# A change to a kernel

A Trainium2 kernel in Tile for eight cores. Each change is traced through the code before it is run; then its result is given, and at the end why.

## The inputs

From the reference program:

~~~python
kernel_name = 'mk_perceiver_d1_seqx_r2_46bd22'
~~~

The reference program's inputs, by name, type and shape, before any split over the cores:

~~~text
x: bfloat16 [16, 64, 2048]
ctx_4096: bfloat16 [16, 1601, 2048]
L0_xattn_conv_w: bfloat16 [1, 2, 7]
L0_xattn_bn_gamma: bfloat16 [1]
L0_xattn_bn_beta: bfloat16 [1]
L0_attn_wq: bfloat16 [2048, 2048]
L0_attn_wk: bfloat16 [2048, 512]
L0_attn_wv: bfloat16 [2048, 512]
L0_attn_wo: bfloat16 [2048, 2048]
L0_ffn_gate_w: bfloat16 [8, 2048]
L0_ffn_base_w: bfloat16 [2048, 2048]
L0_ffn_base_b: bfloat16 [2048]
L0_ffn_lora_A: bfloat16 [8, 16, 2048]
L0_ffn_lora_B: bfloat16 [8, 2048, 16]
~~~

## The kernel

This version passes the check below. Lines that stand in the diff are not repeated here, as marked.

~~~python
import numpy as np
from concourse import bass, mybir
BF = mybir.dt.bfloat16
F32 = mybir.dt.float32
I32 = mybir.dt.int32
U32 = mybir.dt.uint32
U8 = mybir.dt.uint8
ALU = mybir.AluOpType
ACT = mybir.ActivationFunctionType
AX = mybir.AxisListType
CORES = ("core_a", "core_b", "hbm")
GROUPS = [list(range(8))]
# ... lines 13 to 19 stand in the diff
        "ctx_4096": (CORES, None, None),
        "L0_ffn_base_w": (CORES, None),
        "L0_ffn_lora_B": (None, CORES, None),
    }
def _tables():
    p = np.arange(128)
    t = (p % 64).astype(np.float64)
    freqs = 1.0 / 10000.0 ** (np.arange(0, 64, 2, dtype=np.float64) / 64)
    ang = t[:, None] * freqs[None, :]
    cos, sin = np.cos(ang), np.sin(ang)
    key = np.arange(64)
    causal = np.where(key[None, :] > (p % 64)[:, None], -1e30, 0.0)
    dup0 = (p[:, None] == (p % 64)[None, :]).astype(np.float64)
    dup1 = (p[:, None] == 64 + (p % 64)[None, :]).astype(np.float64)
    blk = np.stack([p < 64, p >= 64], axis=1).astype(np.float64)
    cols = [cos, -sin, sin, np.tile(causal, (1, 8)), dup0, dup1, blk]
    return np.concatenate(cols, axis=1).astype(np.float32)
TAB = dict(cos=0, nsin=32, sin=64, causal=96, dup0=608, dup1=736, blk=864)
TABW = 866
def kernel(tc, ins, outs):
    nc = tc.nc
# ... lines 41 to 50 stand in the diff
    last = mpool.tile([2, D], BF, name="last", tag="c4b")
    nc.sync.dma_start(out=last[:], in_=ctx[:, 1600, :])
# ... lines 53 to 62 stand in the diff
                            pattern=[[-1, 128]], channel_multiplier=1)
    ident = perm.tile([128, 128], BF, name="ident")
    nc.gpsimd.tensor_copy(ident[:], identf[:])
    tabd = nc.inline_tensor(_tables())
    tab = perm.tile([128, TABW], BF, name="tab")
    nc.gpsimd.dma_start(out=tab[:], in_=tabd[:])
# ... lines 69 to 74 stand in the diff
    nc.gpsimd.memset(ones_d[:], 1.0 / 2048.0)
    ones1 = perm.tile([1, 128], BF, name="ones1")
    nc.gpsimd.memset(ones1[:], 1.0)
    onesc = perm.tile([128, 1], BF, name="onesc")
    nc.gpsimd.memset(onesc[:], 1.0 / 2048.0)
    epst = perm.tile([128, 1], F32, name="epst")
    nc.gpsimd.memset(epst[:], 1e-5)
    mhalf = perm.tile([128, 2], F32, name="mhalf")
    nc.gpsimd.memset(mhalf[:], -0.5)
    convw = perm.tile([128, 14], F32, name="convw")
    nc.gpsimd.dma_start(out=convw[:], in_=ins["L0_xattn_conv_w"][:, :, :].rearrange("o i k -> o (i k)").to_broadcast([128, 14]))
# ... lines 86 to 97 stand in the diff
            if k == 0:
                nc.gpsimd.tensor_scalar(band[c][:], J[:, 0:384], w, None, ALU.mult)
# ... lines 100 to 242 stand in the diff
        for (sl, off) in ((slice(0, 16), 2), (slice(1, 17), 1), (slice(2, 18), 0)):
            nc.tensor.matmul(pz[:], band[c][:, off * 128:(off + 1) * 128], F[:, c::2, :, sl], start=(n == 0), stop=(n == 5))
            n += 1
    z = mpool.tile([128, 2, 32], F32, name="z")
    nc.vector.tensor_copy(z[:], pz[:].rearrange("p s b a -> p s (b a)"))
    st = mpool.tile([128, 2, 6], F32, name="zst")
    zmv = mpool.tile([128, 2, 2], F32, name="zmv")
    for s in range(2):
        nc.vector.bn_stats(st[:, s, :], z[:, s, :])
        nc.vector.bn_aggr(zmv[:, s, :], st[:, s, :])
    zall = mpool.tile([128, 8, 4], F32, name="zall")
    with tc.collective(replica_groups=GROUPS, shared_outs=[zall[:]], sems=1) as cc:
        (recv,) = cc.sems
        inc = cc.remote_dma_broadcast_einops(zall[:], zmv[:].rearrange("p s t -> p (s t)"), remote_sem=recv, repeat="R p f -> S p R f")
        cc.wait_inc(recv, 16, acquire=[zall[:]])
    zv = zall[:].rearrange("p r (s t) -> p r s t", s=2)
    pm = psA.tile([128, 8, 2], F32, name="pm", tag="tp", bufs=2)
    nc.tensor.matmul(pm[:], ones_bn[:], zv[:, :, :, 0], start=True, stop=True)
    mu = mpool.tile([128, 2], F32, name="mu")
    nc.vector.reduce_sum(mu[:], pm[:].rearrange("p r s -> p s r"), axis=AX.X)
    dv = mpool.tile([128, 8, 2], F32, name="dv")
    nc.vector.tensor_tensor(dv[:], zv[:, :, :, 0], mu[:, None, :].to_broadcast([128, 8, 2]), ALU.subtract)
    nc.vector.tensor_tensor(dv[:], dv[:], dv[:], ALU.mult)
    nc.vector.tensor_tensor(dv[:], dv[:], zv[:, :, :, 1], ALU.add)
    pm2 = psA.tile([128, 8, 2], F32, name="pm2", tag="tp", bufs=2)
    nc.tensor.matmul(pm2[:], ones_bn[:], dv[:], start=True, stop=True)
    var = mpool.tile([128, 2], F32, name="var")
    nc.vector.reduce_sum(var[:], pm2[:].rearrange("p r s -> p s r"), axis=AX.X)
    nc.vector.tensor_scalar(var[:], var[:], 1e-5, None, ALU.add)
    rz = mpool.tile([128, 2], F32, name="rz")
    nc.gpsimd.tensor_tensor(rz[:], var[:], mhalf[:], ALU.pow)
    nc.vector.tensor_scalar(rz[:], rz[:], bng[:, 0:1], None, ALU.mult)
    u = mpool.tile([128, 2, 32], F32, name="u")
    for s in range(2):
        nc.vector.tensor_scalar(u[:, s, :], z[:, s, :], mu[:, s:s + 1], rz[:, s:s + 1], ALU.subtract, ALU.mult)
    nc.vector.tensor_scalar(u[:], u[:], bng[:, 1:2], 0.0, ALU.add, ALU.max)
    A = mpool.tile([128, 2, 2, 16], BF, name="A")
    eu = mpool.tile([128, 64], F32, name="eu")
    nc.scalar.activation(eu[:], u[:].rearrange("p s f -> p (s f)"), ACT.Exp, scale=-1.0)
    nc.vector.tensor_scalar(eu[:], eu[:], 1.0, None, ALU.add)
    nc.vector.reciprocal(eu[:], eu[:])
# ... lines 284 to 308 stand in the diff
    r2 = perm.tile([128, 3], F32, name="r2")
    nc.vector.tensor_scalar(r2[:, 2:3], pv[:], 1e-5, None, ALU.add)
    nc.gpsimd.tensor_tensor(r2[:, 0:1], r2[:, 2:3], mhalf[:, 0:1], ALU.pow)
# ... lines 312 to 327 stand in the diff
    def proj(key, perm_cols):
        ps = psB.tile([128, 512], F32, name="mm", tag="mm", bufs=4)
        for kt in range(NLT):
            rhs = wt[key][:, kt, :]
            if perm_cols:
                rhs = rhs.rearrange("p (h i t) -> p h t i", h=8, t=2)
            nc.tensor.matmul(ps[:], y1T[:, kt, :], rhs, start=(kt == 0), stop=(kt == NLT - 1))
        return ps
    def rope(ps, scale, outs_):
        qs = spool.tile([128, 8, 2, 32], BF, name="qs", bufs=2)
        nc.scalar.activation(qs[:].rearrange("p h t i -> p (h t i)"), ps[:], ACT.Copy, scale=scale)
        ta = spool.tile([128, 8, 2, 32], BF, name="ta", bufs=2)
        tb = spool.tile([128, 8, 2, 32], BF, name="tb", bufs=2)
        nc.vector.tensor_tensor(ta[:].rearrange("p h t i -> p (h t) i"), qs[:].rearrange("p h t i -> p (h t) i"), cosb[:, None, :].to_broadcast([128, 16, 32]), ALU.mult)
        nc.vector.tensor_tensor(tb[:, :, 0, :], qs[:, :, 1, :], nsb[:, None, :].to_broadcast([128, 8, 32]), ALU.mult)
        nc.vector.tensor_tensor(tb[:, :, 1, :], qs[:, :, 0, :], sb_[:, None, :].to_broadcast([128, 8, 32]), ALU.mult)
        for o in outs_:
            nc.vector.tensor_tensor(o, ta[:].rearrange("p h t i -> p h (t i)"), tb[:].rearrange("p h t i -> p h (t i)"), ALU.add)
    pk = proj("k", True)
    kd = spool.tile([128, 8, 2, 64], BF, name="kd")
    rope(pk, r2[:, 0:1], [kd[:, :, 0, :], kd[:, :, 1, :]])
    kT = spool.tile([128, 8, 2, 2, 64], BF, name="kT")
    nc.gpsimd.memset(kT[:], 0.0)
    ptk = psB.tile([128, 8, 128], BF, name="ptk", tag="tp", bufs=2)
    for g in range(8):
        nc.tensor.transpose(ptk[:, g, :], kd[:, g].rearrange("p a d -> p (a d)"), ident[:])
    for h2 in range(2):
        hp = slice(h2 * 64, h2 * 64 + 64)
        nc.vector.tensor_copy(kT[hp, :, :, h2, :], ptk[hp].rearrange("p g (b k) -> p g b k", b=2))
    pvv = proj("v", False)
    vs = spool.tile([128, 512], BF, name="vs")
    nc.scalar.activation(vs[:], pvv[:], ACT.Copy, scale=r2[:, 0:1])
    vd = []
    for b in range(2):
        pd = psB.tile([128, 512], F32, name="pd", tag="mm", bufs=4)
        nc.tensor.matmul(pd[:], tab[:, TAB[f"dup{b}"]:TAB[f"dup{b}"] + 128], vs[:], start=True, stop=True)
        t = spool.tile([128, 8, 2, 64], BF, name=f"vd{b}")
        nc.gpsimd.memset(t[:], 0.0)
        for h2 in range(2):
            hp = slice(h2 * 64, h2 * 64 + 64)
# ... lines 368 to 382 stand in the diff
            for i in range(4):
                nc.tensor.matmul(s[b * 64:(b + 1) * 64, 2 * i:2 * i + 2, :], qT[:, i, b * 64:(b + 1) * 64],
                                 kT[:, (q * 8 + 2 * i) // 4, b], start=False, stop=(i == 3))
        mx = spool.tile([128, 8], F32, name="smx", bufs=2)
        nc.vector.reduce_max(mx[:], s[:], axis=AX.X)
        sd = spool.tile([128, 8, 64], F32, name="sd", bufs=2)
        nc.vector.tensor_tensor(sd[:], s[:], mx[:, :, None].to_broadcast([128, 8, 64]), ALU.subtract)
        pr = spool.tile([128, 8, 64], BF, name="pr", bufs=2)
        nc.scalar.activation(pr[:], sd[:], ACT.Exp)
# ... lines 392 to 398 stand in the diff
        pT = spool.tile([128, 4, 128], BF, name="pT", bufs=2)
        nc.vector.tensor_copy(pT[:], ptp[:])
        po = psB.tile([128, 4, 128], F32, name="po", tag="po", bufs=1)
        for b in range(2):
            for i in range(4):
# ... lines 404 to 441 stand in the diff
        ps = psB.tile([128, 512], F32, name="mmo", tag="mm", bufs=4)
        for kt in range(NLT):
            nc.tensor.matmul(ps[:], attT[:, kt, :], wt[f"o{c}"][:, kt, :], start=(kt == 0), stop=False)
        for i in range(4):
            nc.tensor.matmul(ps[:, i * 128:(i + 1) * 128], x1T[:, c * 4 + i, :], ident[:], start=False, stop=(i == 3))
# ... lines 447 to 466 stand in the diff
        for i in range(8):
            k = h * 8 + i
            nc.tensor.transpose(pt[:, i, :], y2[:, k * 128:(k + 1) * 128], ident[:])
        nc.scalar.copy(y2T[:, h * 8:(h + 1) * 8, :], pt[:])
    plg = psB.tile([128, 136], F32, name="plg", tag="s", bufs=1)
    for kt in range(NLT):
        nc.tensor.matmul(plg[:], y2T[:, kt, :], lg[:, kt, :], start=(kt == 0), stop=(kt == NLT - 1))
    gl = spool.tile([128, 8], F32, name="gl")
    nc.vector.tensor_copy(gl[:], plg[:, 128:136])
    g8 = spool.tile([128, 8], F32, name="g8")
    nc.vector.max(g8[:], gl[:])
    gtm = spool.tile([128, 8], F32, name="gtm")
    ngt = spool.tile([128, 1], F32, name="ngt")
    nc.vector.tensor_scalar(gtm[:], gl[:], g8[:, 1:2], None, ALU.is_gt, ALU.add, accum_out=ngt[:])
    eqm = spool.tile([128, 8], F32, name="eqm")
    nc.vector.tensor_scalar(eqm[:], gl[:], g8[:, 1:2], None, ALU.is_equal)
    cum = spool.tile([128, 8], F32, name="cum")
    one8 = spool.tile([128, 8], F32, name="one8")
    nc.vector.memset(one8[:], 1.0)
    nc.vector.tensor_tensor_scan(cum[:], one8[:], eqm[:], 0.0, ALU.mult, ALU.add)
    nc.vector.tensor_scalar(cum[:], cum[:], ngt[:, 0:1], 2.5, ALU.add, ALU.is_lt)
    nc.vector.tensor_tensor(eqm[:], eqm[:], cum[:], ALU.mult)
    nc.vector.tensor_tensor(gtm[:], gtm[:], eqm[:], ALU.add)
    nc.vector.tensor_scalar(gl[:], gl[:], g8[:, 0:1], None, ALU.subtract)
    nc.scalar.activation(gl[:], gl[:], ACT.Exp)
    wf = spool.tile([128, 8], F32, name="wf")
    wsum = spool.tile([128, 1], F32, name="wsum")
    nc.vector.tensor_tensor(wf[:], gl[:], gtm[:], ALU.mult)
    nc.vector.reduce_sum(wsum[:], wf[:], axis=AX.X)
    nc.vector.reciprocal(wsum[:], wsum[:])
    nc.vector.tensor_scalar(wf[:], wf[:], wsum[:, 0:1], 2.0, ALU.mult, ALU.mult)
    low = spool.tile([128, 8, 16], BF, name="low")
    nc.vector.tensor_tensor(low[:], plg[:, 0:128].rearrange("p (e r) -> p e r", e=8), wf[:, :, None].to_broadcast([128, 8, 16]), ALU.mult)
    ptw = psB.tile([128, 128], BF, name="ptw", tag="tp", bufs=2)
# ... lines 501 to 521 stand in the diff
~~~

## The check

Each version is built for the chip and then run in the instruction-level simulator with its race detector on. The run must end, and the outputs must be finite and agree with the reference within bounds. A version can fail by a data race, a semaphore race, a deadlock, NaN or inf, wrong values, a read of memory that it has not written, or a refusal by the build. The simulator fills memory that was never written with NaN and refuses most reads of bytes that still belong to an earlier tile. Tile gives a tile its slot at its first write; tiles of one tag take their slots in the order in which the code first writes them, while other ready work may be reordered; a deadlock over slots is found when the kernel is built.

## Change 1, to the kernel above

~~~diff
--- before.py
+++ after.py
@@ -13,7 +13,9 @@
 D = 2048
 NLT = 16
 NCHUNK = 4
-NDVE = 6
+NDVE = 5
+NPOOL = 1
+NPE = NDVE + NPOOL
 def input_shard_spec():
     return {
         "x": (CORES, None, None),
@@ -41,10 +43,9 @@
     out = outs[0]
     x, ctx = ins["x"], ins["ctx_4096"]
     perm = tc.alloc_tile_pool(name="perm", bufs=1)
+    fst = tc.alloc_tile_pool(name="ffnw", bufs=1, side="right")
     wpool = tc.alloc_tile_pool(name="wqkv", bufs=1, side="right")
     mpool = tc.alloc_tile_pool(name="mask", bufs=1)
-    xtok = perm.tile([128, D], BF, name="xtok")
-    nc.sync.dma_start(out=xtok[:], in_=x[:, :, :].rearrange("b c l -> (b c) l"))
     cand = mpool.tile([128, D], BF, name="cand", tag="c4")
     for b in range(2):
         nc.sync.dma_start(out=cand[b * 64:(b + 1) * 64, :], in_=ctx[b, 0:64, :])
@@ -53,10 +54,19 @@
     nat = {}
     def load_nat(j):
         for b in range(2):
-            t = mpool.tile([128, 12, 512], BF, name=f"nat{j}_{b}", tag="nat", bufs=2)
-            nc.sync.dma_start(
-                out=t[:], in_=ctx[b, 64:1600, j * 512:(j + 1) * 512].rearrange("(i p) l -> p i l", p=128))
-            nat[j, b] = t
+            for h in range(2):
+                t = mpool.tile([128, 6, 512], BF, name=f"nat{j}_{b}{h}", tag="nat", bufs=4)
+                nc.sync.dma_start(
+                    out=t[:], in_=ctx[b, 64 + h * 768:832 + h * 768, j * 512:(j + 1) * 512].rearrange("(i p) l -> p i l", p=128))
+                nat[j, b, h] = t
+    xtok = mpool.tile([128, D], BF, name="xtok", tag="xtok")
+    nc.sync.dma_start(out=xtok[:], in_=x[:, :, :].rearrange("b c l -> (b c) l"))
+    load_nat(0)
+    wt = {}
+    def load_w(key, w, c):
+        t = wpool.tile([128, NLT, 512], BF, name="w" + key, tag="w", bufs=4)
+        nc.sync.dma_start(out=t[:], in_=ins["L0_attn_" + w][:, c * 512:(c + 1) * 512].rearrange("(k p) n -> p k n", p=128))
+        wt[key] = t
     identf = perm.tile([128, 128], F32, name="identf")
     nc.gpsimd.memset(identf[:], 0.0)
     nc.gpsimd.affine_select(out=identf[:], in_=identf[:], compare_op=ALU.not_equal, fill=1.0, base=0,
@@ -69,6 +79,8 @@
     ci = perm.tile([128, 1], I32, name="ci")
     nc.gpsimd.iota(ci[0:64, :], pattern=[[0, 1]], base=63, channel_multiplier=-1)
     nc.gpsimd.iota(ci[64:128, :], pattern=[[0, 1]], base=63, channel_multiplier=-1)
+    ident2 = perm.tile([128, 128], BF, name="ident2")
+    nc.gpsimd.tensor_scalar(ident2[:], identf[:], 2.0, None, ALU.mult)
     ones_bn = perm.tile([128, 128], F32, name="ones_bn")
     nc.gpsimd.memset(ones_bn[:], 1.0 / 1024.0)
     ones_d = perm.tile([128, 128], BF, name="ones_d")
@@ -86,12 +98,12 @@
     bng = perm.tile([128, 2], F32, name="bng")
     nc.gpsimd.dma_start(out=bng[:, 0:1], in_=ins["L0_xattn_bn_gamma"][:].rearrange("(a b) -> a b", b=1).to_broadcast([128, 1]))
     nc.gpsimd.dma_start(out=bng[:, 1:2], in_=ins["L0_xattn_bn_beta"][:].rearrange("(a b) -> a b", b=1).to_broadcast([128, 1]))
-    J = mpool.tile([128, 390], F32, name="J")
+    J = mpool.tile([128, 390], F32, name="J", tag="mk", bufs=3)
     nc.gpsimd.memset(J[:], 0.0)
     nc.gpsimd.affine_select(out=J[:], in_=J[:], compare_op=ALU.not_equal, fill=1.0, base=131,
                             pattern=[[-1, 390]], channel_multiplier=1)
     band = [perm.tile([128, 384], F32, name=f"band{c}") for c in range(2)]
-    tmpb = mpool.tile([128, 384], F32, name="tmpb")
+    tmpb = mpool.tile([128, 384], F32, name="tmpb", tag="mk", bufs=3)
     for c in range(2):
         for k in range(7):
             w = convw[:, c * 7 + k:c * 7 + k + 1]
@@ -100,143 +112,181 @@
             else:
                 nc.gpsimd.tensor_scalar(tmpb[:], J[:, k:k + 384], w, None, ALU.mult)
                 nc.gpsimd.tensor_tensor(band[c][:], band[c][:], tmpb[:], ALU.add)
-    load_nat(0)
-    wt = {}
-    def load_w(pool, key, w, c):
-        t = wpool.tile([128, NLT, 512], BF, name="w" + key, tag="w", bufs=4) if pool is wpool else pool.tile([128, NLT, 512], BF, name="w" + key)
-        nc.sync.dma_start(out=t[:], in_=ins["L0_attn_" + w][:, c * 512:(c + 1) * 512].rearrange("(k p) n -> p k n", p=128))
-        wt[key] = t
-    load_w(wpool, "k", "wk", 0)
-    load_w(wpool, "v", "wv", 0)
-    load_w(wpool, "q0", "wq", 0)
-    load_w(wpool, "q1", "wq", 1)
     psA = tc.alloc_tile_pool(name="psA", bufs=1, space=bass.MemoryType.PSUM)
-    def ln_stats(pool, src, nm):
-        st = pool.tile([128, 4, 6], F32, name=nm + "st")
-        for i in range(4):
-            nc.vector.bn_stats(st[:, i, :], src[:, i * 512:(i + 1) * 512])
-        mv = pool.tile([128, 2], F32, name=nm + "mv")
-        nc.vector.bn_aggr(mv[:], st[:])
-        r = pool.tile([128, 2], F32, name=nm + "r")
-        nc.vector.tensor_scalar(r[:, 1:2], mv[:, 1:2], 1e-5, None, ALU.add)
-        nc.gpsimd.tensor_tensor(r[:, 0:1], r[:, 1:2], mhalf[:, 0:1], ALU.pow)
-        return mv, r
-    mv1, r1 = ln_stats(mpool, xtok, "ln1")
-    xn = mpool.tile([128, D], BF, name="xn")
+    keyn = {}
+    def make_key(j):
+        cs = slice(j * 512, (j + 1) * 512)
+        kn = mpool.tile([128, 512], F32, name="keyn", bufs=2)
+        kx = mpool.tile([128, 512], I32, name="keyt", tag="keyt", bufs=1)
+        nc.scalar.copy(kn[:], cand[:, cs])
+        kni = kn[:].bitcast(I32)
+        nc.vector.tensor_scalar(kx[:], kni, 31, ci[:, 0:1], ALU.arith_shift_right, ALU.bitwise_xor)
+        nc.vector.tensor_scalar(kx[:], kx[:], 63, None, ALU.bitwise_and)
+        nc.vector.tensor_tensor(kni, kni, kx[:], ALU.bitwise_or)
+        keyn[j] = kn
+    make_key(0)
+    lst = mpool.tile([128, 4, 6], F32, name="ln1st")
+    for i in range(4):
+        nc.vector.bn_stats(lst[:, i, :], xtok[:, i * 512:(i + 1) * 512])
+    mv1 = mpool.tile([128, 2], F32, name="ln1mv")
+    nc.vector.bn_aggr(mv1[:], lst[:])
+    r1 = mpool.tile([128, 2], F32, name="ln1r")
+    nc.vector.tensor_scalar(r1[:, 1:2], mv1[:, 1:2], 1e-5, None, ALU.add)
+    nc.gpsimd.tensor_tensor(r1[:, 0:1], r1[:, 1:2], mhalf[:, 0:1], ALU.pow)
+    xn = mpool.tile([128, D], BF, name="xn", tag="xn")
     nc.vector.tensor_scalar(xn[:], xtok[:], mv1[:, 0:1], r1[:, 0:1], ALU.subtract, ALU.mult)
-    keyn = mpool.tile([128, D], F32, name="keyn")
-    keyt = mpool.tile([128, D], I32, name="keyt", tag="k8")
-    nc.scalar.copy(keyn[:], cand[:])
-    kni = keyn[:].bitcast(I32)
-    nc.vector.tensor_scalar(keyt[:], kni, 31, ci[:, 0:1], ALU.arith_shift_right, ALU.bitwise_xor)
-    nc.vector.tensor_scalar(keyt[:], keyt[:], 63, None, ALU.bitwise_and)
-    nc.vector.tensor_tensor(kni, kni, keyt[:], ALU.bitwise_or)
     xT = perm.tile([128, NLT, 128], BF, name="xT")
     xnT = mpool.tile([128, NLT, 128], BF, name="xnT")
-    lastT = mpool.tile([128, NLT, 2], BF, name="lastT")
+    last2 = mpool.tile([128, NLT, 2, 2], BF, name="last2")
+    nc.gpsimd.memset(last2[:], -3.0e38)
     F = mpool.tile([128, 4, 2, 18], F32, name="F")
     nc.gpsimd.memset(F[:], 0.0)
     tot = mpool.tile([128, NLT, 2], F32, name="tot")
-    def tr_block(dst, src, n, parts=128):
-        pass
-    for h in range(2):
-        for (dst, src, eng) in ((xT, xtok, nc.scalar), (xnT, xn, nc.scalar)):
-            pt = psA.tile([128, 8, 128], BF, name="ptx", tag="tp", bufs=2)
-            for i in range(8):
-                lt = h * 8 + i
-                nc.tensor.transpose(pt[:, i, :], src[:, lt * 128:(lt + 1) * 128], ident[:])
-            nc.scalar.copy(dst[:, h * 8:(h + 1) * 8, :].bitcast(I32), pt[:].bitcast(I32))
     pl = psA.tile([128, NLT, 2], BF, name="pl", tag="tp", bufs=2)
     for lt in range(NLT):
         nc.tensor.transpose(pl[:, lt, :], last[0:2, lt * 128:(lt + 1) * 128], ident[0:2, 0:2])
-    nc.vector.tensor_copy(lastT[:], pl[:])
-    ptot = psA.tile([128, NLT, 2], F32, name="ptot", tag="tp", bufs=2)
-    for lt in range(NLT):
-        nc.tensor.matmul(ptot[:, lt, :], xn[:, lt * 128:(lt + 1) * 128], tab[:, TAB["blk"]:TAB["blk"] + 2], start=True, stop=True)
-    nc.vector.tensor_copy(tot[:], ptot[:])
-    cfT = mpool.tile([128, NLT, 128], BF, name="cfT", tag="c4b")
-    for j in range(NCHUNK):
-        if j + 1 < NCHUNK:
-            load_nat(j + 1)
+    nc.vector.tensor_copy(last2[:, :, :, 0], pl[:])
+    def transpose_x():
+        for h in range(2):
+            for (dst, src) in ((xT, xtok), (xnT, xn)):
+                pt = psA.tile([128, 8, 128], BF, name="ptx", tag="tp", bufs=2)
+                for i in range(8):
+                    lt = h * 8 + i
+                    nc.tensor.transpose(pt[:, i, :], src[:, lt * 128:(lt + 1) * 128], ident[:])
+                nc.scalar.copy(dst[:, h * 8:(h + 1) * 8, :].bitcast(I32), pt[:].bitcast(I32))
+        ptot = psA.tile([128, NLT, 2], F32, name="ptot", tag="tp", bufs=2)
+        for lt in range(NLT):
+            nc.tensor.matmul(ptot[:, lt, :], xn[:, lt * 128:(lt + 1) * 128], tab[:, TAB["blk"]:TAB["blk"] + 2], start=True, stop=True)
+        nc.vector.tensor_copy(tot[:], ptot[:])
+    cfT = mpool.tile([128, NLT, 128], BF, name="cfT", tag="xn")
+    ST = {}
+    NX = 1538
+    STEPS = (8, 4, 2, 1)
+    def prep(j):
+        if j > 0:
+            make_key(j)
         kt = psA.tile([128, 8, 64], F32, name="kt", tag="kt", bufs=2)
         for i in range(4):
-            lt = j * 4 + i
-            nc.tensor.transpose(kt[:, 2 * i:2 * i + 2, :].rearrange("p a c -> p (a c)"), keyn[:, lt * 128:(lt + 1) * 128], identf[:])
-        XT = []
-        for g in range(8):
-            i, b = g // 2, g % 2
-            xt = mpool.tile([128, 1536], BF, name="xt", tag="xt", bufs=12)
-            for (o, n, tg) in ((0, 8, "tp"), (8, 4, "tq")):
-                pt = psA.tile([128, n, 128], BF, name="pt" + tg, tag=tg, bufs=2)
-                for k in range(n):
-                    nc.tensor.transpose(pt[:, k, :], nat[j, b][:, o + k, i * 128:(i + 1) * 128], ident[:])
-                nc.scalar.copy(xt[:, o * 128:(o + n) * 128].bitcast(I32), pt[:].rearrange("p a b -> p (a b)").bitcast(I32))
-            XT.append(xt)
-        LL = mpool.tile([128, 8, 16, 3], F32, name="LL", bufs=2)
+            nc.tensor.transpose(kt[:, 2 * i:2 * i + 2, :].rearrange("p a c -> p (a c)"), keyn[j][:, i * 128:(i + 1) * 128], identf[:])
+        LL = mpool.tile([128, 8, 16, 2], F32, name="LL", bufs=2)
         S = mpool.tile([128, 8, 16], F32, name="S", bufs=2)
-        kr = mpool.tile([128, 8, 64], F32, name="kr", bufs=2)
+        kr = mpool.tile([128, 8, 64], F32, name="kr", tag="keyt", bufs=1)
         for g in range(8):
             nc.vector.max(S[:, g, 0:8], kt[:, g, :])
+        for g in range(8):
             nc.vector.match_replace(kr[:, g, :], S[:, g, 0:8], kt[:, g, :], -3.0e38)
+        for g in range(8):
             nc.vector.max(S[:, g, 8:16], kr[:, g, :])
-        Tt = mpool.tile([128, 8, 16], F32, name="Tt", bufs=2)
-        Ta = mpool.tile([128, 8, 16], F32, name="Ta", bufs=2)
+        Tt = mpool.tile([128, 8, 16], F32, name="Tt", bufs=1)
+        Ta = mpool.tile([128, 8, 16], F32, name="Ta", bufs=1)
         nc.vector.tensor_scalar(Tt[:].bitcast(I32), S[:].bitcast(I32), -65536, None, ALU.bitwise_and)
         nc.vector.tensor_scalar(Ta[:].bitcast(I32), Tt[:].bitcast(I32), 0x7FFFFFFF, None, ALU.bitwise_and)
         nc.vector.tensor_scalar(Ta[:], Ta[:], 2.0 ** -10, 1e-37, ALU.mult, ALU.add)
         nc.vector.tensor_tensor(LL[:, :, :, 0], Tt[:], Ta[:], ALU.add)
-        nc.vector.tensor_scalar(LL[:, :, :, 1], LL[:, :, :, 0], -1.0, None, ALU.mult)
-        nc.vector.tensor_copy(LL[:, :, :, 2], S[:])
-        M0 = mpool.tile([128, 8], F32, name="M0", bufs=2)
-        nc.vector.memset(M0[:], 0.0)
-        for step in (8, 4, 2, 1):
-            idx = step - 1
-            R = mpool.tile([128, 8], F32, name="R", bufs=2)
-            sm = psA.tile([128, NDVE, 64], F32, name="sm", tag="sm", bufs=1)
-            for g in range(8):
-                if g < NDVE:
-                    mk = mpool.tile([128, 1536], BF, name="mk", tag="mk", bufs=2)
-                    nc.vector.tensor_scalar(mk[:], XT[g][:], LL[:, g, idx, 0:1], None, ALU.is_gt)
-                    for k in range(24):
-                        nc.tensor.matmul(sm[:, g, :], ident[:], mk[:, k * 64:(k + 1) * 64], start=(k == 0), stop=(k == 23))
-                else:
-                    ja = mpool.tile([128, 1536], BF, name="ja", tag="ja", bufs=1)
-                    nc.scalar.activation(ja[:], XT[g][:], ACT.Sign, bias=LL[:, g, idx, 1:2], scale=1.0, accum_out=R[:, g:g + 1])
-            nc.vector.reduce_sum(R[:, 0:NDVE], sm[:], axis=AX.X)
-            nc.vector.tensor_scalar(R[:, NDVE:8], R[:, NDVE:8], 0.5, 768.0, ALU.mult, ALU.add)
-            e = mpool.tile([128, 8], F32, name="e", bufs=2)
-            nc.vector.tensor_tensor(e[:], lastT[:, j * 4:(j + 1) * 4, :].rearrange("p a b -> p (a b)"), LL[:, :, idx, 0], ALU.is_gt)
-            nc.vector.tensor_tensor(e[:], e[:], M0[:], ALU.add)
-            nc.vector.tensor_tensor(R[:], R[:], e[:], ALU.add)
-            f = mpool.tile([128, 8], U8, name="f", bufs=2)
-            nc.vector.tensor_scalar(f[:], R[:], 38.0 - step + 0.5, None, ALU.is_lt)
-            nc.vector.scalar_tensor_tensor(M0[:], f[:], float(step), M0[:], ALU.mult, ALU.add)
-            w = step
-            nc.vector.copy_predicated(
-                LL[:, :, 0:w, :].rearrange("p g w t -> p g (w t)"),
-                f[:, :, None].to_broadcast([128, 8, 3 * w]),
-                LL[:, :, w:2 * w, :].rearrange("p g w t -> p g (w t)"))
+        nc.vector.tensor_scalar(LL[:, NPE:8, :, 0], LL[:, NPE:8, :, 0], -1.0, None, ALU.mult)
+        nc.gpsimd.tensor_copy(LL[:, :, :, 1], S[:])
+        Bd = mpool.tile([128, 8], F32, name="Bd", bufs=2)
+        nc.gpsimd.memset(Bd[:, 0:NPE], 0.0)
+        nc.gpsimd.memset(Bd[:, NPE:8], -float(NX))
+        XT = []
+        for g in range(8):
+            i, b = g // 2, g % 2
+            xt = mpool.tile([128, NX], BF, name="xt", tag="xt", bufs=11)
+            nc.gpsimd.tensor_copy(xt[:, 1536:1538], last2[:, j * 4 + i, b, :])
+            for (o, n, tg) in ((0, 8, "tp"), (8, 4, "tq")):
+                pt = psA.tile([128, n, 128], BF, name="pt" + tg, tag=tg, bufs=2)
+                for k in range(n):
+                    nc.tensor.transpose(pt[:, k, :], nat[j, b, (o + k) // 6][:, (o + k) % 6, i * 128:(i + 1) * 128], ident[:])
+                nc.scalar.copy(xt[:, o * 128:(o + n) * 128].bitcast(I32), pt[:].rearrange("p a b -> p (a b)").bitcast(I32))
+            XT.append(xt)
+        ST[j] = (kt, LL, Bd, XT)
+    def count(j, p):
+        kt, LL, Bd, XT = ST[j]
+        step = STEPS[p]
+        idx = step - 1
+        R = mpool.tile([128, 8], F32, name="R", bufs=3)
+        sm = psA.tile([128, NPE, 64], F32, name="sm", tag="sm", bufs=2)
+        def pe_sum(g, m):
+            for k in range(24):
+                nc.tensor.matmul(sm[:, g, :], ident2[:], m[:, k * 64:(k + 1) * 64], start=(k == 0), stop=False)
+            nc.tensor.matmul(sm[:, g, 0:2], ident2[:], m[:, 1536:1538], start=False, stop=True)
+        for g in list(range(NDVE, 8)) + list(range(NDVE)):
+            if g < NDVE:
+                mk = mpool.tile([128, NX], BF, name="mk", tag="mk", bufs=3)
+                nc.vector.tensor_scalar(mk[:], XT[g][:], LL[:, g, idx, 0:1], None, ALU.is_gt)
+                pe_sum(g, mk)
+            elif g < NPE:
+                mp = mpool.tile([128, NX], BF, name="mp", tag="mp", bufs=1)
+                nc.gpsimd.tensor_scalar(mp[:], XT[g][:], LL[:, g, idx, 0:1], None, ALU.is_gt)
+                pe_sum(g, mp)
+            else:
+                ja = mpool.tile([128, NX], mybir.dt.int8, name="ja", tag="ja", bufs=1)
+                nc.scalar.activation(ja[:], XT[g][:], ACT.Sign, bias=LL[:, g, idx, 0:1], scale=1.0, accum_out=R[:, g:g + 1])
+        nc.vector.reduce_sum(R[:, 0:NPE], sm[:], axis=AX.X)
+        f = mpool.tile([128, 8], F32, name="f", bufs=3)
+        nc.vector.scalar_tensor_tensor(f[:], R[:], -(2.0 * (38 - step) + 1.0), Bd[:], ALU.add, ALU.is_lt)
+        if p < 3:
+            nc.vector.scalar_tensor_tensor(Bd[:], f[:], -2.0 * step, Bd[:], ALU.mult, ALU.add)
+        nc.vector.copy_predicated(
+            LL[:, :, 0:step, :].rearrange("p g w t -> p g (w t)"),
+            f[:, :, None].bitcast(U32).to_broadcast([128, 8, 2 * step]),
+            LL[:, :, step:2 * step, :].rearrange("p g w t -> p g (w t)"))
+    def features(j):
+        kt, LL, Bd, XT = ST[j]
         msk = mpool.tile([128, 8, 64], BF, name="msk", bufs=2)
-        nc.vector.tensor_tensor(msk[:], kt[:], LL[:, :, 0, 2:3].to_broadcast([128, 8, 64]), ALU.is_gt)
+        nc.vector.tensor_tensor(msk[:], kt[:], LL[:, :, 0, 1:2].to_broadcast([128, 8, 64]), ALU.is_gt)
         cf = cfT[:, j * 4:(j + 1) * 4, :].rearrange("p a (b c) -> p (a b) c", b=2)
         xv = xnT[:, j * 4:(j + 1) * 4, :].rearrange("p a (b c) -> p (a b) c", b=2)
-        nc.vector.tensor_tensor(cf, xv, msk[:], ALU.mult)
+        eng = nc.vector if j == NCHUNK - 1 else nc.gpsimd
+        eng.tensor_tensor(cf, xv, msk[:], ALU.mult)
         sf = mpool.tile([128, 8, 64], BF, name="sf", bufs=2)
-        nc.vector.tensor_tensor(sf[:], xv, cf, ALU.subtract)
+        eng.tensor_tensor(sf[:], xv, cf, ALU.subtract)
         fs = slice(1 + j * 4, 1 + (j + 1) * 4)
-        mx = mpool.tile([128, 3, 8], F32, name="mx", bufs=2)
-        nc.vector.reduce_max(mx[:, 0, :], cf, axis=AX.X)
-        nc.vector.reduce_max(mx[:, 1, :], sf[:], axis=AX.X)
-        nc.vector.reduce_sum(mx[:, 2, :], cf, axis=AX.X)
         def fv(k):
             return F[:, k, :, fs].rearrange("p b a -> p a b")
-        def m3(k):
-            return mx[:, k, :].rearrange("p (a b) -> p a b", b=2)
-        nc.vector.tensor_copy(fv(0), m3(0))
-        nc.vector.tensor_copy(fv(2), m3(1))
-        nc.vector.tensor_scalar(fv(1), m3(2), 1.0 / 38.0, None, ALU.mult)
-        nc.vector.tensor_tensor(m3(2), tot[:, j * 4:(j + 1) * 4, :], m3(2), ALU.subtract)
-        nc.vector.tensor_scalar(fv(3), m3(2), 1.0 / 26.0, None, ALU.mult)
+        def g4(t):
+            return t.rearrange("p (a b) c -> p a b c", b=2)
+        cs = mpool.tile([128, 4, 2], F32, name="cs", bufs=2)
+        nc.vector.reduce_sum(cs[:], g4(cf), axis=AX.X)
+        nc.vector.reduce_max(fv(0), g4(cf), axis=AX.X)
+        nc.vector.reduce_max(fv(2), g4(sf[:]), axis=AX.X)
+        nc.gpsimd.tensor_scalar(fv(1), cs[:], 1.0 / 38.0, None, ALU.mult)
+        nc.gpsimd.tensor_tensor(cs[:], tot[:, j * 4:(j + 1) * 4, :], cs[:], ALU.subtract)
+        nc.gpsimd.tensor_scalar(fv(3), cs[:], 1.0 / 26.0, None, ALU.mult)
+    fw = {}
+    def load_ffn():
+        for i in range(2):
+            t = mpool.tile([128, D], BF, name=f"fbw{i}", tag="nat", bufs=4)
+            nc.sync.dma_start(out=t[:], in_=ins["L0_ffn_base_w"][i * 128:(i + 1) * 128, :])
+            fw["bw", i] = t
+        t = mpool.tile([128, 2304], BF, name="fla", tag="nat", bufs=4)
+        lb = t[:, 2048:2304].rearrange("p (t e r) -> p t e r", t=2, e=8)
+        nc.sync.dma_start(out=t[:, 0:2048], in_=ins["L0_ffn_lora_A"][:, :, :].rearrange("e r d -> (e r) d"))
+        for i in range(2):
+            nc.sync.dma_start(out=lb[:, i], in_=ins["L0_ffn_lora_B"][:, i * 128:(i + 1) * 128, :].rearrange("e o r -> o e r"))
+        u = mpool.tile([8, D], BF, name="fgw", tag="nat", bufs=4)
+        nc.sync.dma_start(out=u[:], in_=ins["L0_ffn_gate_w"][:, :])
+        fw["la"], fw["lb"], fw["gw"] = t[:, 0:2048], lb, u[:]
+    prep(0)
+    load_nat(1)
+    load_w("k", "wk", 0)
+    transpose_x()
+    for s in range(10):
+        if s % 2 == 0 and s // 2 + 1 < NCHUNK:
+            pass
+        for j in range(NCHUNK):
+            p = s - 2 * j
+            if 0 <= p < 4:
+                count(j, p)
+                if p == 3:
+                    features(j)
+        if s % 2 == 0 and s // 2 + 1 < NCHUNK:
+            prep(s // 2 + 1)
+            if s // 2 + 2 < NCHUNK:
+                load_nat(s // 2 + 2)
+                load_w(("v", "q0")[s // 2], ("wv", "wq")[s // 2], 0)
+    load_ffn()
+    load_w("q1", "wq", 1)
     pz = psA.tile([128, 2, 2, 16], F32, name="pz", tag="tp", bufs=2)
     n = 0
     for c in range(2):
@@ -284,25 +334,51 @@
     eu4 = eu[:].rearrange("p (s b a) -> p s b a", s=2, b=2)
     nc.vector.tensor_tensor(A[:, 0], eu4[:, 0], eu4[:, 1], ALU.subtract)
     nc.vector.tensor_copy(A[:, 1], eu4[:, 1])
+    bT = fst.tile([128, 17, 256], BF, name="bT")
+    lg = fst.tile([128, NLT, 136], BF, name="lg")
+    for t in range(2):
+        for h in range(2):
+            pt = psA.tile([128, 8, 128], BF, name="ptb", tag="tp", bufs=2)
+            for i in range(8):
+                k = h * 8 + i
+                nc.tensor.transpose(pt[:, i, :], fw["bw", t][:, k * 128:(k + 1) * 128], ident[:])
+            nc.scalar.copy(bT[:, h * 8:(h + 1) * 8, t * 128:(t + 1) * 128], pt[:])
+        pt = psA.tile([128, 128], BF, name="ptlb", tag="tq", bufs=2)
+        nc.tensor.transpose(pt[:], fw["lb"][:, t].rearrange("p e r -> p (e r)"), ident[:])
+        nc.scalar.copy(bT[:, 16, t * 128:(t + 1) * 128], pt[:])
+    for h in range(2):
+        pt = psA.tile([128, 8, 128], BF, name="ptl", tag="tp", bufs=2)
+        pg = psA.tile([128, 8, 8], BF, name="ptg", tag="tq", bufs=2)
+        for i in range(8):
+            k = h * 8 + i
+            nc.tensor.transpose(pt[:, i, :], fw["la"][:, k * 128:(k + 1) * 128], ident[:])
+            nc.tensor.transpose(pg[:, i, :], fw["gw"][:, k * 128:(k + 1) * 128], ident[0:8, 0:8])
+        nc.scalar.copy(lg[:, h * 8:(h + 1) * 8, 0:128], pt[:])
+        nc.scalar.copy(lg[:, h * 8:(h + 1) * 8, 128:136], pg[:])
     x1T = perm.tile([128, NLT, 128], BF, name="x1T")
     y1T = perm.tile([128, NLT, 128], BF, name="y1T")
-    sq = mpool.tile([128, NLT, 128], BF, name="sq", tag="c4")
-    t12 = mpool.tile([128, 2, NLT, 128], BF, name="t12", tag="k8")
-    t1, t2 = t12[:, 0], t12[:, 1]
-    psB = None
+    sq = mpool.tile([128, NLT, 128], BF, name="sq", tag="xtok")
+    t1 = mpool.tile([128, NLT, 128], BF, name="t1", tag="c4")
+    t2 = mpool.tile([128, NLT, 128], BF, name="t2", tag="c4b")
     pmean = psA.tile([128, 128], F32, name="pmean", tag="tp", bufs=2)
-    for b in range(2):
-        bs = slice(b * 64, (b + 1) * 64)
-        for (s, srcT, tt) in ((1, xnT, t1), (0, cfT, t2)):
-            nc.vector.tensor_tensor(tt[:, :, bs], srcT[:, :, bs], A[:, s, b, :][:, :, None].to_broadcast([128, 16, 64]), ALU.mult)
-    nc.vector.tensor_tensor(t1, t1, t2, ALU.add)
-    nc.vector.tensor_tensor(x1T[:], t1, xT[:], ALU.add)
-    for lt in range(NLT):
-        nc.tensor.matmul(pmean[:], ones_d[:], x1T[:, lt, :], start=(lt == 0), stop=(lt == NLT - 1))
+    def bc(s, qs):
+        return A[:, s, :, qs].rearrange("p b a -> p a b")[:, :, :, None].to_broadcast([128, 4, 2, 64])
+    def v4(t, qs):
+        return t[:, qs, :].rearrange("p a (b c) -> p a b c", b=2)
+    for q in range(4):
+        qs = slice(q * 4, (q + 1) * 4)
+        nc.gpsimd.tensor_tensor(v4(t1, qs), v4(xnT, qs), bc(1, qs), ALU.mult)
+        nc.vector.tensor_tensor(v4(t2, qs), v4(cfT, qs), bc(0, qs), ALU.mult)
+        nc.vector.tensor_tensor(t2[:, qs, :], t2[:, qs, :], xT[:, qs, :], ALU.add)
+        nc.vector.tensor_tensor(x1T[:, qs, :], t2[:, qs, :], t1[:, qs, :], ALU.add)
+        for lt in range(q * 4, (q + 1) * 4):
+            nc.tensor.matmul(pmean[:], ones_d[:], x1T[:, lt, :], start=(lt == 0), stop=(lt == NLT - 1))
     mean1 = mpool.tile([128, 128], BF, name="mean1")
     nc.vector.tensor_copy(mean1[:], pmean[:])
-    nc.vector.tensor_tensor(y1T[:], x1T[:], mean1[:, None, :].to_broadcast([128, 16, 128]), ALU.subtract)
-    nc.scalar.activation(sq[:], y1T[:], ACT.Square)
+    for q in range(4):
+        qs = slice(q * 4, (q + 1) * 4)
+        nc.vector.tensor_tensor(y1T[:, qs, :], x1T[:, qs, :], mean1[:, None, :].to_broadcast([128, 4, 128]), ALU.subtract)
+        nc.scalar.activation(sq[:, qs, :], y1T[:, qs, :], ACT.Square)
     pv = psA.tile([128, 1], F32, name="pv", tag="tp", bufs=2)
     for lt in range(NLT):
         nc.tensor.matmul(pv[:], sq[:, lt, :], onesc[:], start=(lt == 0), stop=(lt == NLT - 1))
@@ -312,16 +388,19 @@
     nc.vector.tensor_scalar(r2[:, 1:2], r2[:, 0:1], 0.125, None, ALU.mult)
     psA.release()
     mpool.release()
+    gpool = tc.alloc_tile_pool(name="gbase", bufs=1)
+    G = gpool.tile([128, 8, 17 * 256], BF, name="G")
     psB = tc.alloc_tile_pool(name="psB", bufs=1, space=bass.MemoryType.PSUM)
     spool = tc.alloc_tile_pool(name="attn", bufs=1)
-    load_w(wpool, "q2", "wq", 2)
-    load_w(wpool, "q3", "wq", 3)
-    oo = spool.tile([128, 2, NLT, 512], BF, name="oo", tag="big")
-    for c in range(2):
-        nc.sync.dma_start(out=oo[:, c], in_=ins["L0_attn_wo"][:, c * 512:(c + 1) * 512].rearrange("(k p) n -> p k n", p=128))
-        wt[f"o{c}"] = oo[:, c]
-    load_w(wpool, "o2", "wo", 2)
-    load_w(wpool, "o3", "wo", 3)
+    load_w("q2", "wq", 2)
+    load_w("q3", "wq", 3)
+    with tc.collective(replica_groups=GROUPS, shared_outs=[G[:]], sems=1) as cc:
+        (recv,) = cc.sems
+        cc.remote_dma_broadcast_einops(G[:], bT[:].rearrange("p k o -> p (k o)"), remote_sem=recv, repeat="R p f -> S p R f")
+        cc.wait_inc(recv, 16, acquire=[G[:]])
+    G4 = G[:].rearrange("p r (k o) -> p r k o", k=17)
+    for c in range(4):
+        load_w(f"o{c}", "wo", c)
     cosb = tab[:, TAB["cos"]:TAB["cos"] + 32]
     nsb = tab[:, TAB["nsin"]:TAB["nsin"] + 32]
     sb_ = tab[:, TAB["sin"]:TAB["sin"] + 32]
@@ -368,15 +447,18 @@
             nc.scalar.copy(t[hp, :, h2, :], pd[hp, :].rearrange("p (g d) -> p g d", g=8))
         vd.append(t)
     attT = spool.tile([128, NLT, 128], BF, name="attT")
-    for q in range(4):
-        pq = proj(f"q{q}", True)
+    PQ = {}
+    def qproj(q):
+        PQ[q] = proj(f"q{q}", True)
+    def attend(q):
+        pq = PQ[q]
         qr = spool.tile([128, 8, 64], BF, name="qr", bufs=2)
         rope(pq, r2[:, 1:2], [qr[:]])
         ptq = psB.tile([128, 4, 128], BF, name="ptq", tag="tp", bufs=2)
         for i in range(4):
             nc.tensor.transpose(ptq[:, i, :], qr[:, 2 * i:2 * i + 2, :].rearrange("p h d -> p (h d)"), ident[:])
         qT = spool.tile([128, 4, 128], BF, name="qT", bufs=2)
-        nc.vector.tensor_copy(qT[:], ptq[:])
+        nc.scalar.copy(qT[:], ptq[:])
         s = psB.tile([128, 8, 64], F32, name="s", tag="s", bufs=1)
         nc.tensor.matmul(s[:], ident[:], tab[:, TAB["causal"]:TAB["causal"] + 512], start=True, stop=False)
         for b in range(2):
@@ -392,7 +474,7 @@
         sm = spool.tile([128, 8], F32, name="ssm", bufs=2)
         nc.vector.reduce_sum(sm[:], pr[:], axis=AX.X)
         nc.vector.reciprocal(sm[:], sm[:])
-        nc.vector.tensor_tensor(pr[:], pr[:], sm[:, :, None].to_broadcast([128, 8, 64]), ALU.mult)
+        nc.gpsimd.tensor_tensor(pr[:], pr[:], sm[:, :, None].to_broadcast([128, 8, 64]), ALU.mult)
         ptp = psB.tile([128, 4, 128], BF, name="ptp", tag="tp", bufs=2)
         for i in range(4):
             nc.tensor.transpose(ptp[:, i, :], pr[:, 2 * i:2 * i + 2, :].rearrange("p h d -> p (h d)"), ident[:])
@@ -404,38 +486,11 @@
                 nc.tensor.matmul(po[:, i, b * 64:(b + 1) * 64], vd[b][:, (q * 8 + 2 * i) // 4].rearrange("p h d -> p (h d)"),
                                  pT[:, i, b * 64:(b + 1) * 64], start=True, stop=True)
         nc.scalar.copy(attT[:, q * 4:(q + 1) * 4, :], po[:])
-    bw = spool.tile([128, 2, D], BF, name="bw")
-    nc.sync.dma_start(out=bw[:], in_=ins["L0_ffn_base_w"][:, :].rearrange("(t p) d -> p t d", p=128))
-    lb = spool.tile([128, 2, 8, 16], BF, name="lb")
-    for t in range(2):
-        nc.sync.dma_start(out=lb[:, t], in_=ins["L0_ffn_lora_B"][:, t * 128:(t + 1) * 128, :].rearrange("e o r -> o e r"))
-    bT = spool.tile([128, 17, 256], BF, name="bT")
-    for t in range(2):
-        for h in range(2):
-            pt = psB.tile([128, 8, 128], BF, name="ptb", tag="tp", bufs=2)
-            for i in range(8):
-                k = h * 8 + i
-                nc.tensor.transpose(pt[:, i, :], bw[:, t, k * 128:(k + 1) * 128], ident[:])
-            nc.scalar.copy(bT[:, h * 8:(h + 1) * 8, t * 128:(t + 1) * 128], pt[:])
-        pt = psB.tile([128, 128], BF, name="ptlb", tag="tp", bufs=2)
-        nc.tensor.transpose(pt[:], lb[:, t].rearrange("p e r -> p (e r)"), ident[:])
-        nc.scalar.copy(bT[:, 16, t * 128:(t + 1) * 128], pt[:])
-    la = spool.tile([128, D], BF, name="la", tag="f4")
-    nc.sync.dma_start(out=la[:], in_=ins["L0_ffn_lora_A"][:, :, :].rearrange("e r d -> (e r) d"))
-    gw = spool.tile([8, D], BF, name="gw")
-    nc.sync.dma_start(out=gw[:], in_=ins["L0_ffn_gate_w"][:, :])
-    lg = spool.tile([128, NLT, 136], BF, name="lg")
-    for h in range(2):
-        pt = psB.tile([128, 8, 128], BF, name="ptl", tag="tp", bufs=2)
-        pg = psB.tile([128, 8, 8], BF, name="ptg", tag="tp", bufs=2)
-        for i in range(8):
-            k = h * 8 + i
-            nc.tensor.transpose(pt[:, i, :], la[:, k * 128:(k + 1) * 128], ident[:])
-            nc.tensor.transpose(pg[:, i, :], gw[:, k * 128:(k + 1) * 128], ident[0:8, 0:8])
-        nc.scalar.copy(lg[:, h * 8:(h + 1) * 8, 0:128], pt[:])
-        nc.scalar.copy(lg[:, h * 8:(h + 1) * 8, 128:136], pg[:])
-    bb = spool.tile([1, D], BF, name="bb")
-    nc.sync.dma_start(out=bb[:], in_=ins["L0_ffn_base_b"][:].rearrange("(a d) -> a d", a=1))
+    qproj(0)
+    for q in range(4):
+        if q < 3:
+            qproj(q + 1)
+        attend(q)
     x2 = spool.tile([128, D], F32, name="x2")
     st3 = spool.tile([128, 4, 6], F32, name="st3")
     for c in range(4):
@@ -447,20 +502,16 @@
         nc.scalar.copy(x2[:, c * 512:(c + 1) * 512], ps[:])
         nc.vector.bn_stats(st3[:, c, :], ps[:])
     wpool.release()
-    gpool = tc.alloc_tile_pool(name="gbase", bufs=1, side="right")
-    G = gpool.tile([128, 8, 17 * 256], BF, name="G")
-    with tc.collective(replica_groups=GROUPS, shared_outs=[G[:]], sems=1) as cc:
-        (recv,) = cc.sems
-        cc.remote_dma_broadcast_einops(G[:], bT[:].rearrange("p k o -> p (k o)"), remote_sem=recv, repeat="R p f -> S p R f")
-        cc.wait_inc(recv, 16, acquire=[G[:]])
-    G4 = G[:].rearrange("p r (k o) -> p r k o", k=17)
+    epool = tc.alloc_tile_pool(name="every", bufs=1, side="right")
+    bb = epool.tile([1, D], BF, name="bb")
+    nc.sync.dma_start(out=bb[:], in_=ins["L0_ffn_base_b"][:].rearrange("(a d) -> a d", a=1))
     mv3 = spool.tile([128, 2], F32, name="mv3")
     nc.vector.bn_aggr(mv3[:], st3[:])
     r3 = spool.tile([128, 2], F32, name="r3")
     nc.vector.tensor_scalar(r3[:, 1:2], mv3[:, 1:2], 1e-5, None, ALU.add)
     nc.gpsimd.tensor_tensor(r3[:, 0:1], r3[:, 1:2], mhalf[:, 0:1], ALU.pow)
-    y2 = spool.tile([128, D], BF, name="y2", tag="f4")
-    y2T = spool.tile([128, NLT, 128], BF, name="y2T")
+    y2 = epool.tile([128, D], BF, name="y2")
+    y2T = epool.tile([128, NLT, 128], BF, name="y2T")
     for h in range(2):
         nc.vector.tensor_scalar(y2[:, h * 1024:(h + 1) * 1024], x2[:, h * 1024:(h + 1) * 1024], mv3[:, 0:1], r3[:, 0:1], ALU.subtract, ALU.mult)
         pt = psB.tile([128, 8, 128], BF, name="pty", tag="tp", bufs=2)
@@ -501,21 +552,26 @@
     nc.tensor.transpose(ptw[:], low[:].rearrange("p e r -> p (e r)"), ident[:])
     lowT = spool.tile([128, 128], BF, name="lowT")
     nc.scalar.copy(lowT[:], ptw[:])
-    fin = spool.tile([128, D], BF, name="fin", tag="f4")
-    every = spool.tile([128, 8, D], BF, name="every", tag="big")
+    fin = epool.tile([128, D], BF, name="fin")
+    every = [epool.tile([128, 8, 512], BF, name=f"every{c}") for c in range(4)]
+    outv = out[:, :, :].rearrange("(r b) c d -> (b c) r d", b=2)
+    with tc.collective(replica_groups=GROUPS, shared_outs=[t[:] for t in every], sems=4) as cc:
+        recv = cc.sems
+        for c in range(4):
+            ps = psB.tile([128, 512], F32, name="mmf", tag="mm", bufs=4)
+            for kt in range(NLT):
+                nc.tensor.matmul(ps[:], y2T[:, kt, :], G4[:, 2 * c:2 * c + 2, kt, :], start=(kt == 0), stop=False)
+            nc.tensor.matmul(ps[:], ones1[:], bb[:, c * 512:(c + 1) * 512], start=False, stop=False)
+            nc.tensor.matmul(ps[:], lowT[:], G4[:, 2 * c:2 * c + 2, 16, :], start=False, stop=True)
+            nc.vector.tensor_tensor(fin[:, c * 512:(c + 1) * 512], ps[:], x2[:, c * 512:(c + 1) * 512], ALU.add)
+            cc.remote_dma_broadcast_einops(every[c][:], fin[:, c * 512:(c + 1) * 512], remote_sem=recv[c], repeat="R p f -> S p R f")
+        for c in range(4):
+            cc.wait_inc(recv[c], 16, acquire=[every[c][:]])
     for c in range(4):
-        ps = psB.tile([128, 512], F32, name="mmf", tag="mm", bufs=4)
-        for kt in range(NLT):
-            nc.tensor.matmul(ps[:], y2T[:, kt, :], G4[:, 2 * c:2 * c + 2, kt, :], start=(kt == 0), stop=False)
-        nc.tensor.matmul(ps[:], ones1[:], bb[:, c * 512:(c + 1) * 512], start=False, stop=False)
-        nc.tensor.matmul(ps[:], lowT[:], G4[:, 2 * c:2 * c + 2, 16, :], start=False, stop=True)
-        nc.vector.tensor_tensor(fin[:, c * 512:(c + 1) * 512], ps[:], x2[:, c * 512:(c + 1) * 512], ALU.add)
-    with tc.collective(replica_groups=GROUPS, shared_outs=[every[:]], sems=1) as cc:
-        (recv,) = cc.sems
-        cc.remote_dma_broadcast_einops(every[:], fin[:], remote_sem=recv, repeat="R p f -> S p R f")
-        cc.wait_inc(recv, 16, acquire=[every[:]])
-    nc.sync.dma_start(out=out[:, :, :].rearrange("(r b) c d -> (b c) r d", b=2), in_=every[:])
+        nc.sync.dma_start(out=outv[:, :, c * 512:(c + 1) * 512], in_=every[c][:])
     spool.release()
     psB.release()
     gpool.release()
+    epool.release()
+    fst.release()
     perm.release()
~~~

### Trace

1. The hunks, in order.
   - Constants: `NDVE = 5`, `NPOOL = 1`, `NPE = 6`.
   - Pools: `fst` is new on the right, and `xtok` moves to `mpool`.
   - `load_nat`: half tiles `[128, 6, 512]`, tag "nat", `bufs=4`. `load_w` always uses `wpool`.
   - `ident2` holds twice the identity. `J` and `tmpb` join tag "mk", `bufs=3`.
   - Keys are made per chunk. `last2` carries the last token plus a sentinel.
   - `prep(j)`, `count(j, p)` and `features(j)` replace the chunk loop; "xt" goes from 12 to 11 slots and "sm" from 1 to 2.
   - A ten-step pipeline interleaves the chunks. `load_ffn` reuses "nat".
   - FFN transposes move into psA. The x1/y1 work is split in quarters, partly on Pool.
   - `G` moves to the left side and its broadcast comes earlier. `qproj` runs one group ahead.
   - `epool` is new, and the final broadcast is in four pieces with four semaphores.

2. Count arithmetic. PE groups sum `ident2` times a 0/1 mask over 24 blocks of 64 columns plus `m[:, 1536:1538]`, so R = 2·count. ACT groups sum signs over 1538 elements, so R = 2·count − 1538, the sentinel −3.0e38 always giving −1. `Bd` starts at 0 and −1538 respectively. The test `R - (2*(38-step)+1) < Bd` equals the old `count + M0 < 38 - step + 0.5`, because `Bd` drops by 2·step where f is 1. For step 8 the constant is −61, half of it 30.5, as before. The arithmetic holds.

3. New operands. `f` is F32 with values 0.0 and 1.0; viewed as `U32` the mask is 0 or 0x3f800000, nonzero where true. `LL[:, NPE:8, :, 0]` is negated for groups 6 and 7, which use it as bias. The new Pool instructions (among them `mp`, `cf`, `sf`, `cs`, `pr`, `t1`, the tail of `xt`) have only SBUF operands; `sm` and `kt` are read by VectorE and PE writes them. No Pool operand is in PSUM, which the Trainium skill forbids.

4. Are all xt columns written before a read? Columns 1536:1538 come from `last2`, whose slot 1 has the memset and slot 0 the copy of `pl`; 0:1024 and 1024:1536 come from the two scalar copies. Closed by `xt[:, o * 128:(o + n) * 128]`.

5. PSUM banks. psA: tp 2, tq 2, kt 2, sm 2 = 8. psB: mm 4, tp 2, po 1, s 1 = 8. Both exactly full, no excess.

6. SBUF in the first phase, bytes per partition, rounded up to 32. perm is 19,424 (three 4,096 tiles, `band` 3,072, `tab` 1,760, the small rest). fst is 8,704 + 4,352 = 13,056. wpool is 4 × 16,384 = 65,536. In mpool: nat 24,576; xt 11 × 3,104 = 34,144; mk 9,312; mp 3,104; ja 1,568; the 4 KiB tags c4, c4b, xtok, xn and the tile xnT 20,480; keyn and keyt 6,144; msk and sf 4,096; LL, S, Tt, Ta 4,096; small tiles about 2,850. That is about 110,370, and the total is about 208,390 against about 212,992. It fits with about 4.6 KB left, less than two further xt slots.

7. SBUF in the second phase: perm 19,424 + G 69,632 + fst 13,056 + wpool 65,536 = 167,648. attn adds about 43,070 (`x2` 8,192, rope tiles 6,144, `kT`, `attT`, `sd` and the two `vd` tiles 4,096 each, others). The total is about 210,720, which also fits. `epool` needs 16,384 + 32,768 = 49,152 in the 65,536 left by `wpool`. Release order on each side is last in, first out.

8. Tags with two owners. "xn": `cfT` is first written in `features(0)`, after `transpose_x()`, which holds the last reads of `xn`. "c4": `t1` follows `make_key(3)`, the last read of `cand`. "keyt": `kx` and `kr` alternate, each finished before the next is needed. "nat": each later group of four follows the `prep` that reads the previous one. None of these close a cycle.

9. The pipeline by hand, from `p = s - 2 * j`.
   - Before the loop: `prep(0)`, 8 xt tiles.
   - s=0: `count(0,0)`, then `prep(1)`, 8 more xt tiles.
   - s=1: `count(0,1)`.
   - s=2: `count(0,2)`, `count(1,0)`, then `prep(2)`.
   - s=3: `count(0,3)`, `features(0)`, `count(1,1)`.

   Every count reads all eight tiles of its chunk through `XT[g][:]`, so the tiles of chunk 0 stay live until `count(0,3)`.

10. Slots of "xt": chunk 0 holds 8 of 11. `prep(1)` fills `XT[1][0]`, `[1]`, `[2]`. The first write of `XT[1][3]`, `nc.gpsimd.tensor_copy(xt[:, 1536:1538], ...)`, needs `XT[0][0]` released, so it needs the g=0 read in `count(0,3)`. Does other work get past this? `count(0,1)` and `count(0,2)` need only chunk 0 and the sm, mk, mp, ja, R and f tags; the stuck transposes hold only tp and tq slots. Those two counts can run if ready work is reordered, so the wait is harmless so far.

11. Can `count(0,3)` run as well? Its `mk` tiles come after those of `count(1,0)` in code order, because s=2 precedes s=3, and tiles of one tag are first written in code order. In `count(1,0)` the masks for g=0, 1, 2 can be written. The g=3 line `nc.vector.tensor_scalar(mk[:], XT[g][:], ...)` reads `XT[1][3]`, which has no slot. The cycle is:
    - `XT[1][3]` waits for release of `XT[0][0]`;
    - that release waits for the g=0 mask of `count(0,3)`;
    - that mask comes behind the g=3 mask of `count(1,0)` in tag "mk";
    - the g=3 mask waits for `XT[1][3]`.

12. Does a second slot of another tag break it? "mk" has three slots, but order, not number, holds it. "mp" gives the same cycle: the tile of `count(1,0)` needs `XT[1][5]`, and the tile of `count(0,3)` comes after it. "ja" does so through `XT[1][6]`. "sm" is ordered in the same way, though its matmuls read no xt tile: its first write in `count(1,0)` can come no earlier than a mask of that count, and group 5 stands first in code. Sixteen xt tiles are needed at once against `bufs=11`. The old code finished each chunk before the next one's counts, so its 12 were enough.

13. Remaining places. The final collective has one semaphore per piece, `recv[c]`, each waited for 16 on its own buffer `every[c]`. `q2` to `o3` wait on tag "w" for projections already ahead of them in code. `qproj` one ahead keeps at most two pq tiles in four "mm" slots.

14. Weighing. The arithmetic, operands, banks and space close; tight space is the riskiest of these. The slot cycle follows from `bufs=11`, the s=2 and s=3 order, and the first-write order of "mk", "mp" and "ja", on every schedule. It is met when slots are assigned at build, before any value can be wrong. The forecast is a deadlock; the remaining doubt is whether first-write order holds strictly across tiles that are not ready.

Verdict before the run: it deadlocks (chance of passing: 9 in 100).

### Result

The version deadlocked.

~~~text
concourse.bass_interp.DeadlockException: Deadlock detected!
Tile Bd_1430 (needed by I-1431, InstMemset from kernel.py::189) is waiting for a slot of tag 'Bd' (without tag= or offset=, a tile's tag is its name) of pool 'mask' (bufs=2); all of that tag's slots are held by Bd_274, Bd_708.
Tile xt_765 (needed by I-766, InstTensorCopy from kernel.py::195) is waiting for a slot of tag 'xt' (without tag= or offset=, a tile's tag is its name) of pool 'mask' (bufs=11); all of that tag's slots are held by xt_277, xt_295, xt_313, xt_331, xt_349, xt_367, xt_385, xt_403, xt_711, xt_729, xt_747.
Tile nat2_00_855 (needed by I-856, InstDMACopy from kernel.py::59) is waiting for a slot of tag 'nat' of pool 'mask' (bufs=4); all of that tag's slots are held by nat1_00_421, nat1_01_423, nat1_10_425, nat1_11_427.
Tile pttp_803 (needed by I-804, InstMatmult from kernel.py::199) is waiting for a slot of tag 'tp' of pool 'psA' (bufs=2); all of that tag's slots are held by pttp_767, pttp_785.
Tile pttq_813 (needed by I-814, InstMatmult from kernel.py::199) is waiting for a slot of tag 'tq' of pool 'psA' (bufs=2); all of that tag's slots are held by pttq_777, pttq_795.
Tile kt_1390 (needed by I-1391, InstMatmult from kernel.py::170) is waiting for a slot of tag 'kt' (without tag= or offset=, a tile's tag is its name) of pool 'psA' (bufs=2); all of that tag's slots are held by kt_234, kt_668.
Tile wq2_4129 (needed by I-4130, InstDMACopy from kernel.py::68) is waiting for a slot of tag 'w' of pool 'wqkv' (bufs=4); all of that tag's slots are held by wk_429, wq0_1585, wq1_3910, wv_863.
If the tiles on a line above must be live at the same time, raise bufs= for their tag or give some of them another tag.
Core 0, ins I-784, InstTensorCopy from kernel.py::195 deadlocked waiting for instruction I-766, InstTensorCopy from kernel.py::195 to start in instruction I-784
[cut]
~~~

## Trying a fix

Steps 11 and 12 found this: xt_765 is XT[1][3], refused because xt_277 to xt_403 and xt_711 to xt_747 fill bufs=11. The interleaving needs sixteen. Five more take 15,520 bytes; cutting tag "w" to three slots frees 16,384 and keeps count order.

~~~diff
--- before.py
+++ after.py
@@ -65,5 +65,5 @@
     wt = {}
     def load_w(key, w, c):
-        t = wpool.tile([128, NLT, 512], BF, name="w" + key, tag="w", bufs=4)
+        t = wpool.tile([128, NLT, 512], BF, name="w" + key, tag="w", bufs=3)
         nc.sync.dma_start(out=t[:], in_=ins["L0_attn_" + w][:, c * 512:(c + 1) * 512].rearrange("(k p) n -> p k n", p=128))
         wt[key] = t
@@ -192,5 +192,5 @@
         for g in range(8):
             i, b = g // 2, g % 2
-            xt = mpool.tile([128, NX], BF, name="xt", tag="xt", bufs=11)
+            xt = mpool.tile([128, NX], BF, name="xt", tag="xt", bufs=16)
             nc.gpsimd.tensor_copy(xt[:, 1536:1538], last2[:, j * 4 + i, b, :])
             for (o, n, tg) in ((0, 8, "tp"), (8, 4, "tq")):
~~~

Chunks j and j+1 now fit together, and chunk j+2 waits only for count(j,3), whose predecessors in every tag can run. Bd, LL and kt wait for the same point. Phase one falls by 864 bytes, to about 207,500; epool's 49,152 equal the three weight slots. wq1 now waits for proj("k"), which needs nothing from it. The main risk is a value or race fault in the new pipeline that the deadlock hid. Chance of passing: 76 in 100.

The patched version passed the check.

The run confirms that the deadlock is gone and that the interleaved pipeline passes with both edits, though the patched version was not run on a chip. "needs sixteen" is unproven: only 11 and 16 were run. "Bd, LL and kt wait for the same point" is false: `Bd` ends in `count(j,3)`, `LL` and `kt` in `features(j)`. So "waits only for count(j,3)" is false too: chunk j+2 also waits for `features(j)`, which needs nothing from chunk j+2. The patch cures the fault for the check. It gives up one weight prefetch; `p = s - 3 * j`, rescheduled, would give up the interleaving instead.

## Why change 1 failed

The deciding rule is Tile's, given with the check: tiles of one tag are first written in code order. Ready work may be reordered, but a mask of `count(0,3)` cannot pass an unready mask of `count(1,0)` in its own tag. The kernel before the change ran all four steps of a chunk before the next chunk's first, so no later chunk's mask stood in front of the reads that free `xt` slots.

On a chip. The build stops while the instructions are being ordered, so no program exists and nothing reaches a chip.

The trace in hindsight. The forecast was right. Steps 9 to 11 decided it, and the message confirms the slot count of steps 9 and 10 and the stuck transposes of step 10. Step 13 is false, though harmless, where it says that `q2` to `o3` wait for projections already ahead of them in code: these `load_w` calls all stand before `pk = proj("k", True)`, so they wait for slots that later-coded projections release. None of those projections needs the load that waits for it, so no cycle closes there, and the patched version passed with three such slots. The sixteen tiles of step 12 are the count in code order at `count(1,0)`; the runs show that 11 slots fail and 16 pass, not the least number that would pass. The `mk`, `mp` and `ja` legs of step 12 suffice without `sm`. Steps 10 and 11 are too narrow where they tie `XT[1][3]` to the release of `XT[0][0]` alone: the message lists all eleven holders, and any slot that came free would serve. The last reads of the eight chunk 0 tiles are all in `count(0,3)`, and the three legs together block every one of them. Recounted, the totals of steps 6 and 7, about 208,390 and 210,720 bytes, hold for the failing version, with 4,096 bytes for the two `vd` tiles together. The doubt left in step 14, whether first-write order holds for tiles that are not ready, is settled as far as the deadlock shows.

To carry over. When a loop is turned into a software pipeline that interleaves two chunks, count the tiles both chunks must keep live against `bufs`, and follow the tags they share: a later chunk's earlier-coded tile can block the read that would release the first chunk's slots.
